# A change to a kernel

A Trainium2 kernel in raw Bass. Each change is traced through the code before it is run; then its result is given, and at the end why.

## The kernel

This version passes the check below. Parts that the changes do not touch are left out, as marked.

~~~python
from contextlib import ExitStack
import concourse.bass as bass
from concourse import mybir
F32 = mybir.dt.float32
F16 = mybir.dt.float16
BF16 = mybir.dt.bfloat16
I32 = mybir.dt.int32
I16 = mybir.dt.int16
ALU = mybir.AluOpType
ACT = mybir.ActivationFunctionType
AX = mybir.AxisListType
ENGINE = mybir.EngineType
P = 128
D = 128
HEADS = 8
CH = D // HEADS
ROW = HEADS * (CH + 1)
DE = 32
# ... lines 19 to 25 left out
STRIDE = 2 * IN_BANK
PAIRS = 4
AHEAD = 4
F16_SCALE = 4096.0
class Shapes:
    def __init__(self, n_nodes, n_edges):
        self.n = n_nodes
        self.nb = -(-n_nodes // P)
        self.last = n_nodes - (self.nb - 1) * P
        self.edges = n_edges
        self.tiles = -(-n_edges // P)
        self.quads = -(-self.tiles // 4)
        self.pairs = self.tiles // 2
# ... lines 39 to 41 left out
        self.cut = self.nc // 8
# ... lines 43 to 49 left out
        self.groups = -(-(self.pairs + self.nb - 1) // 2)
        self.padded = -(-self.groups // 16) * 16
    def rows(self, b):
# ... lines 53 to 55 left out
        self.sem, self.base, self.n = sem, base, 0
    def up(self, step=1):
        self.n += step
        return self.sem, step
    def at(self, value):
        return self.base + value
class Net:
    def __init__(self, nc, ctx, s, io, out):
        self.nc, self.ctx, self.s, self.io, self.out = nc, ctx, s, io, out
        self.psum = ctx.enter_context(nc.psum_tensor("psum", [P, 8, 512], F32))
# ... lines 66 to 69 left out
    def sb(self, scope, name, shape, dt=F32, side="left"):
        self.names += 1
        return scope.enter_context(self.nc.sbuf_tensor(f"{name}_{self.names}", shape, dt, side=side))
    def dram(self, name, shape, dt=F32):
        return self.nc.dram_tensor(name, shape, dt, kind="Internal").ap()
    def flag(self, name, gathers=False):
        if self.free[gathers]:
            sem, base = self.free[gathers].pop()
        else:
            self.names += 1
            sem, base = self.ctx.enter_context(self.nc.semaphore(f"{name}_{self.names}")), 0
        self.held.append((gathers, Signal(sem, base)))
        return self.held[-1][1]
# ... lines 83 to 89 left out
        _, values = self.nc.values_load_multi_w_load_instructions(
            row[:, lo:hi], engines=[engine], min_val=0, max_val=top,
            skip_runtime_bounds_check_because="the tables are clamped to this range on the chip")
        return list(values)
class Registers:
    def __init__(self, k, engine, row, n, top, at_once=8):
        self.k, self.engine, self.row, self.n, self.top, self.at_once = k, engine, row, n, top, at_once
# ... lines 97 to 102 left out
    def at(self, i):
        if i % self.at_once == 0:
            self.fill(i + self.at_once)
        return self.ready.pop(i)
# ... lines 107 to 124 left out
        self.src = k.sb(scope, name + "_src", [P, nch, self.width], I32)
# ... lines 126 to 130 left out
        io = self.k.io
# ... lines 132 to 164 left out
class CountTables:
    KEEP = 16
# ... lines 167 to 170 left out
        def sb(name, shape, dt=F32):
            return k.sb(scope, name, shape, dt, "right")
        self.key, self.low = sb("c_key", [P, n + 1], F16), sb("c_low", [P, n + 1], F16)
        self.words = STRIDE // 2 + 1
        self.place = sb("c_place", [1, s.strides, self.words], I32)
# ... lines 176 to 183 left out
        def sb(name, shape, dt=F32):
            return k.sb(scope, name, shape, dt)
        self.src, self.dst = sb("src_rows", [P, 2, kb, P], I32), sb("dst_rows", [P, 2, kb, P], I32)
# ... lines 187 to 193 left out
        self.before = sb("before", [P, kb, n], F16)
# ... lines 195 to 199 left out
        self.clear, self.pair, self.column = (sb(x, [1, s.strides], I32) for x in ("c_clear", "c_pair", "c_column"))
# ... lines 201 to 206 left out
        for rows in (self.src, self.dst):
            e.memset(rows[:, :, self.kb - 1, :], 0).then_inc(*self.blank.up())
    def sync(self, e):
        io, kb, last, tiles = self.k.io, self.kb, self.last, self.k.s.tiles
# ... lines 211 to 214 left out
        for rows, of, here in ((self.dst, io["dst_rows"], self.dst_here), (self.src, io["src_rows"], self.src_here)):
# ... lines 216 to 221 left out
    def vector(self, e):
# ... lines 223 to 229 left out
        for lo in range(0, n, tiles):
            few = min(n - lo, tiles)
# ... lines 232 to 269 left out
        for to, of in ((self.lows, self.iota), (self.keys, self.far)):
            e.tensor_copy(to[:, :, :], of[:, :].rearrange("p (n o) -> p n o", o=1)
                               .to_broadcast([P, of.shape[1], 2])).then_inc(*v.up())
        for c, (lo, hi) in enumerate(self.cuts):
            at, few = 4 * (c % 2), hi - lo
            cut, near = slice(lo, hi), self.near[:, c % 2, 0:few]
# ... lines 276 to 303 left out
        for to, more in ((self.clear, 1), (self.pair, PAIRS - 1)):
# ... lines 305 to 319 left out
    def tensor(self, e):
# ... lines 321 to 323 left out
        for c, (lo, hi) in enumerate(self.cuts):
            at, few = 4 * (c % 2), hi - lo
# ... lines 326 to 343 left out
def tables(k, c):
    s, io = k.s, k.io
# ... lines 346 to 349 left out
    with ExitStack() as scope:
        def sb(name, shape, dt=F32):
            return k.sb(scope, name, shape, dt)
        src_pairs, dst_pairs = (io[x].rearrange("(g k) e -> g (k e)", k=2) for x in ("src_rows", "dst_rows"))
        groups = Path(k, scope, "e", io["dst_last"], 2, src_pairs, dst_pairs, 7, s.nb, 2 * s.padded)
        en = groups.nch
        steps = en * P
        k.e_src = k.dram("e_src", (P, 4 * s.padded), I32)
        k.e_rel = k.dram("e_rel", (P, 4 * s.padded))
        k.e_rel_rows = k.dram("e_rel_rows", (s.padded, 2 * wide), I16)
        k.e_new = [k.dram(x, (s.padded, 2 * wide), BF16) for x in ("e_new_before", "e_new_behind")]
        k.e_rows = k.dram("e_rows", (3, steps))
        k.e_regs = k.dram("e_regs", (2, steps), I32)
# ... lines 363 to 366 left out
        e_first = sb("first", [P, en])
        srct, relt = sb("srct", [P, steps, 2], I32), sb("relt", [P, steps, 2])
        pair, rowf = sb("pair", [P, 2, en]), sb("rowf", [2 * en, P], I32)
# ... lines 370 to 381 left out
        new_ready, stored = k.flag("new_ready"), k.flag("stored")
        turns = []
        for q in range(en):
            for j in range(2):
                cut = slice(q * P, (q + 1) * P)
# ... lines 387 to 391 left out
        def place(i):
# ... lines 393 to 398 left out
        with k.nc.Block() as block:
            @block.vector
            def _(e):
# ... lines 402 to 418 left out
                e.tensor_scalar(key[:, :, :], rel[:, :, :], -1.0, float(P), ALU.max, ALU.min).then_inc(*v.up())
# ... lines 420 to 443 left out
            def _(e):
                c.tensor(e)
                e.wait_ge(ident_here.sem, ident_here.at(16))
                for i, (_, what) in enumerate(turns):
                    if i == 0:
                        e.wait_ge(edges_ready.sem, edges_ready.at(1))
                    if i == early:
                        e.wait_ge(new_ready.sem, new_ready.at(2))
                        e.wait_ge(rows_ready.sem, rows_ready.at(1))
                    if i >= 8:
                        e.wait_ge(moved.sem, moved.at(i - 7))
                    rows = what.shape[0]
                    e.transpose(place(i), what, k.ident[0:rows, 0:rows]).then_inc(*turned.up())
            @block.gpsimd
            def _(e):
                c.gpsimd(e)
                groups.gpsimd(e)
            @block.scalar
            def _(e):
                c.scalar(e)
            @block.sync
            def _(e):
# ... lines 466 to 479 left out
                e.dma_start(k.e_src, srct[:, 0:2 * s.padded, :].rearrange("p g k -> p (g k)")).then_inc(*stored.up(16))
                e.dma_start(k.e_rel, relt[:, 0:2 * s.padded, :].rearrange("p g k -> p (g k)")).then_inc(*stored.up(16))
                e.dma_start(k.e_regs.rearrange("a (c s) -> (a c) s", s=P), rowf[:, :]).then_inc(*stored.up(16))
                for q, r in chunks:
                    e.dma_start(rel_rows[q * P:q * P + r, :], rel16[0:r, q, :]).then_inc(*stored.up(16))
                for j in range(2):
                    e.wait_ge(new_ready.sem, new_ready.at(j + 1))
                    for q, r in chunks:
                        e.dma_start(new_rows[j][q * P:q * P + r, :], new16[0:r, j, q, :]).then_inc(*stored.up(16))
                e.wait_ge(moved.sem, moved.at(early + 1))
                e.dma_start(k.e_rows.rearrange("a (c s) -> (a c) s", s=P), rows3[:, :]).then_inc(*stored.up(16))
                e.wait_ge(stored.sem, stored.at(stored.n))
        k.stage_over()
def count_matrix(k, c, counts, room):
    s, w = k.s, k.s.w
    keep, ring, cols = c.KEEP, 3, s.nb * s.w
# ... lines 496 to 515 stand in the diff
                    for to, table, of in ((lows, c.lows, c.low), (keys, c.keys, c.key)):
                        wide_of = to.shape[3]
                        of_step = of[:, lo:lo + few].rearrange("p (n o i) -> p n o i", o=1, i=2)
                        every = table[:, :, :].rearrange("p (o v) i -> p o v i", o=1)
                        e.tensor_tensor(
                            to[:, q % ring, 0:few // 2, :, :], every.to_broadcast([P, few // 2, wide_of, 2]),
                            of_step.to_broadcast([P, few // 2, wide_of, 2]), ALU.is_equal).then_inc(*hots.up())
            @block.tensor
            def _(e):
                def clear(bank):
                    return e.matmul(bank, none[:, 0:P], none[:, 0:1], start=True, stop=True, skip_group_check=True)
                words = Registers(k, ENGINE.PE, c.place[0:1, :, :].rearrange("p a b -> p (a b)"),
# ... lines 528 to 533 left out
                for j in range(s.strides):
                    if j % AHEAD == 0:
                        of_strides = words.take(j * c.words)
                    place = of_strides[j % AHEAD * c.words:(j % AHEAD + 1) * c.words]
                    ahead = place[STRIDE // 2].with_bounds(min_val=0, max_val=PAIRS - 1)
                    if j >= 2:
                        e.wait_ge(copied.sem, copied.at(j - 1))
                    two = k.psum[:, bass.ds(2 * ahead, 2), :]
                    for i in range(2):
                        clear(two[:, i, 511:512])
                    if j % per == 0:
                        e.wait_ge(hots.sem, hots.at(2 * (j // per) + 2))
                    for i in range(j * STRIDE, min(s.csteps, (j + 1) * STRIDE)):
                        word = place[i // 2 - j * STRIDE // 2]
                        at = (word >> 16 if i % 2 else word & 0xffff).with_bounds(min_val=0, max_val=SLOT * 31)
                        hot = (slice(None), i // keep % ring, i % keep // 2, slice(None), i % 2)
# ... lines 550 to 553 left out
            def _(e):
# ... lines 555 to 560 left out
                for j in range(s.strides):
                    if j % 8 == 0:
                        out = outs.take(j)
                    pair = (out[j % 8] >> 16).with_bounds(min_val=0, max_val=PAIRS - 1)
# ... lines 565 to 570 left out
                    read_out(k.psum[:, bass.ds(2 * pair, 2), :], bass.ds(column, wide)).then_inc(*copied.up())
                e.wait_ge(counted.sem, counted.at(s.strides))
                for fill in range(s.fills - 2, s.fills):
                    e.wait_ge(copied.sem, copied.at(copied.n))
                    pair = 2 * (fill % PAIRS)
                    few = min(STRIDE, s.windows - fill * STRIDE)
                    read_out(k.psum[:, pair:pair + 2, :],
                                       slice(fill * wide, fill * wide + few * w), few).then_inc(*copied.up())
        k.stage_over()
class Norm:
# ... lines 581 to 609 left out
    def row(self, e, y, b, func):
# ... lines 611 to 618 left out
def layer0_sums(k, x_out, nodes, ht, counts):
    s, io = k.s, k.io
    nc, cut = s.nc, s.cut
    ring, parts = 3, 4
    wide = nc // parts
    qd = agg = x_out[:, :, :].rearrange("p b f -> p (b f)")[:, 0:nc]
    with ExitStack() as scope:
        def sb(name, shape, dt=F32):
            return k.sb(scope, name, shape, dt)
# ... lines 628 to 633 left out
        loaded, padded = k.flag("sums_loaded"), k.flag("sums_padded")
# ... lines 635 to 640 left out
            def _(e):
                e.wait_ge(padded.sem, padded.at(1))
                load_nodes(k, e, nodes, loaded)
                for to, what in ((w_msg[:, 0:D], io["L0_gnn_W_msg"]), (w_msg[:, D:D + 1], io["L0_gnn_W_att"][0:D, :]),
                                 (w_dst[:, :], io["L0_gnn_W_att"][D:2 * D, :]),
                                 (b_msg[:, :], io["L0_gnn_b_msg"].partition_broadcast(P)),
                                 (b_att[:, :], io["L0_gnn_b_att"].partition_broadcast(P))):
                    e.dma_start(to, what).then_inc(*loaded.up(16))
# ... lines 649 to 712 left out
def layer0_gates(k, x_out, nodes, ht):
    s, io, cut = k.s, k.io, k.s.cut
    agg = x_out[:, :, :].rearrange("p b f -> p (b f)")[:, 0:s.nc]
    new = nodes[:, :, :].rearrange("p b f -> p (b f)")
    with ExitStack() as scope:
        def sb(name, shape, dt=F32):
            return k.sb(scope, name, shape, dt)
# ... lines 720 to 724 left out
        products, gates, tanh_in, tanh, mixed = (k.flag(x) for x in (
# ... lines 726 to 729 left out
            def _(e):
                for to, what in ((w_ih[:, :], io["L0_gnn_W_ih_t"]), (w_hh[:, :], io["L0_gnn_W_hh_t"]),
                                 (cols[:, 0:3], io["L0_gnn_b_ih_t"]), (cols[:, 3:6], io["L0_gnn_b_hh_t"]),
                                 (cols[:, 6:7], k.column("L0_gnn_gamma")), (cols[:, 7:8], k.column("L0_gnn_beta"))):
                    e.dma_start(to, what).then_inc(*loaded.up(16))
            @block.tensor
            def _(e):
                e.wait_ge(loaded.sem, loaded.at(16 * 6))
                for c in range(8):
                    cs, g = slice(c * cut, (c + 1) * cut), c % 2
                    rb, zb, nb_, hb = (k.bank[4 * g + j][:, 0:cut] for j in range(4))
                    if c >= 2:
                        e.wait_ge(mixed.sem, mixed.at(c - 1))
                    for ps, j in ((rb, 0), (zb, 1)):
                        e.matmul(ps, w_ih[:, j * D:(j + 1) * D], agg[:, cs], start=True, stop=False).then_inc(*products.up())
                        e.matmul(ps, w_hh[:, j * D:(j + 1) * D], ht[:, cs], start=False, stop=True).then_inc(*products.up())
                    e.matmul(nb_, w_ih[:, 2 * D:], agg[:, cs], start=True, stop=True).then_inc(*products.up())
                    e.matmul(hb, w_hh[:, 2 * D:], ht[:, cs], start=True, stop=True).then_inc(*products.up())
# ... lines 748 to 805 left out
def add_turned(k, x_out, yt, old):
    s = k.s
    padded, loaded = k.flag("add_padded"), k.flag("add_loaded")
    turned, moved = k.flag("turned"), k.flag("moved")
    base = x_out if old is None else old
    with k.nc.Block() as block:
        if old is not None:
            @block.sync
            def _(e):
                e.wait_ge(padded.sem, padded.at(1))
                load_nodes(k, e, old, loaded)
        @block.vector
        def _(e):
            if old is not None:
                e.memset(old[:, s.nb - 1, :], 0.0).then_inc(*padded.up())
                e.memset(x_out[:, s.nb - 1, :], 0.0).then_inc(*padded.up())
                e.wait_ge(padded.sem, padded.at(2))
                e.wait_ge(loaded.sem, loaded.at(32))
            for b in range(s.nb):
                rows = s.rows(b)
                e.wait_ge(turned.sem, turned.at(b + 1))
                e.tensor_tensor(x_out[0:rows, b, :], k.bank[b % 8][0:rows, 0:P], base[0:rows, b, :], ALU.add).then_inc(*moved.up())
        @block.tensor
        def _(e):
            for b in range(s.nb):
                rows = s.rows(b)
                if b >= 8:
                    e.wait_ge(moved.sem, moved.at(b - 7))
                e.transpose(k.bank[b % 8][0:rows, 0:P], yt[:, b * P:b * P + rows], k.ident[:, :]).then_inc(*turned.up())
# ... lines 835 to 844 left out
        self.k, self.halves, self.rows = k, halves, rows
# ... lines 846 to 862 left out
def hop(k, e, counts, halves, hopped, freed, first):
    s = k.s
    for b in range(s.nb):
        rows, q = s.rows(b), first + b
# ... lines 867 to 872 left out
def layer1(k, x, rdeg, counts):
# ... lines 874 to 877 left out
    with ExitStack() as scope:
        def sb(name, shape, dt=F32):
            return k.sb(scope, name, shape, dt)
        halves = [sb("halves", [P, s.nb, 2 * D + 1], F16) for _ in range(2)]
        with ExitStack() as inner:
            rows = k.sb(inner, "hs", [P, s.nb, D])
            first = Halves(k, inner, x, halves[0], rows)
# ... lines 885 to 887 left out
                def _(e):
                    e.memset(halves[1][:, :, :], 0.0)
                @block.scalar
                def _(e):
                    first.scalar(e)
                @block.vector
                def _(e):
                    first.vector(e, v)
# ... lines 896 to 905 left out
            def _(e):
                for c, lo, hi in cuts:
                    if c >= 2:
                        e.wait_ge(part_summed.sem, part_summed.at(c - 1))
                    e.dma_start(part[:, c % 2, 0:hi - lo, :], by_row[:, lo:hi, :]).then_inc(*part_here[c % 2].up(16))
            @block.tensor
            def _(e):
                for n in range(3):
                    if n:
                        e.wait_ge(low.sem, low.at(n * s.nb))
                    hop(k, e, counts, halves[n % 2], hopped, means, n * s.nb)
# ... lines 917 to 966 left out
def layer2(k, x, rdeg, counts):
    s, io, cut = k.s, k.io, k.s.cut
    with ExitStack() as scope:
        def sb(name, shape, dt=F32):
            return k.sb(scope, name, shape, dt)
# ... lines 972 to 983 left out
                def _(e):
                    for j, name in enumerate(names):
                        e.dma_start(cols[:, j:j + 1], k.column("L2_gnn_" + name)).then_inc(*loaded.up(16))
                @block.scalar
                def _(e):
                    e.wait_ge(loaded.sem, loaded.at(16 * len(names)))
                    for j in range(2):
                        e.activation(fac[:, j, 0:1], cols[:, 4 * j + 3:4 * j + 4], ACT.Sqrt, bias=k.eps[:, 0:1]).then_inc(*roots.up())
                    h.scalar(e)
# ... lines 993 to 1017 left out
                def _(e):
                    for b in range(s.nb):
                        e.wait_ge(h.norm.rows_done.sem, h.norm.rows_done.at(b + 1))
                        if b >= 8:
                            e.wait_ge(moved.sem, moved.at(b - 7))
                        e.transpose(k.bank[b % 8][:, 0:P], rows_of[:, b, :], k.ident[:, :]).then_inc(*turned.up())
# ... lines 1024 to 1047 left out
                def _(e):
                    for b in range(s.nb):
                        r = s.rows(b)
                        e.wait_ge(hopped.sem, hopped.at(b + 1))
                        if b >= 2:
                            e.wait_ge(moved.sem, moved.at(b - 1))
                        e.activation(tmp[0:r, b % 2, 0, :], k.bank[b % 8][0:r, D:2 * D], ACT.Copy,
                                              scale=rdeg[0:r, b:b + 1]).then_inc(*lower.up())
# ... lines 1056 to 1078 left out
            def _(e):
                for j, name in enumerate(("W1", "W2", "W_self")):
                    e.dma_start(w[:, j, :], io[f"L2_gnn_{name}_t"]).then_inc(*loaded.up(16))
            @block.tensor
            def _(e):
                e.wait_ge(loaded.sem, loaded.at(48))
                for c in range(8):
                    cs, g = slice(c * cut, (c + 1) * cut), c % 2
                    p1, p2, p3 = (k.bank[4 * g + j][:, 0:cut] for j in range(3))
                    if c >= 2:
                        e.wait_ge(done.sem, done.at(c - 1))
                    e.matmul(p1, w[:, 0, :], mt[:, cs], start=True, stop=True).then_inc(*through.up())
                    e.matmul(p3, w[:, 2, :], ht[:, cs], start=True, stop=True).then_inc(*through.up())
                    e.wait_ge(relu.sem, relu.at(c + 1))
                    e.matmul(p2, w[:, 1, :], mid[:, g, 0, :], start=True, stop=True).then_inc(*through.up())
            @block.scalar
            def _(e):
                for c in range(8):
                    g = c % 2
                    if c >= 2:
                        e.wait_ge(done.sem, done.at(c - 1))
                    e.wait_ge(through.sem, through.at(3 * c + 1))
                    e.activation(mid[:, g, 0, :], k.bank[4 * g][:, 0:cut], ACT.Relu, bias=fac[:, 0, 1:2],
                                         scale=fac[:, 0, 0:1]).then_inc(*relu.up())
                    e.wait_ge(through.sem, through.at(3 * c + 2))
                    e.activation(mid[:, g, 1, :], k.bank[4 * g + 2][:, 0:cut], ACT.Identity,
                                        bias=fac[:, 1, 1:2], scale=1.0 / F16_SCALE).then_inc(*own.up())
            @block.vector
            def _(e):
                for c in range(8):
                    cs, g = slice(c * cut, (c + 1) * cut), c % 2
                    e.wait_ge(through.sem, through.at(3 * c + 3))
                    e.wait_ge(own.sem, own.at(c + 1))
                    e.scalar_tensor_tensor(mt[:, cs], k.bank[4 * g + 1][:, 0:cut], fac[:, 1, 0:1],
                                                   mid[:, g, 1, :], ALU.mult, ALU.add).then_inc(*done.up())
# ... lines 1114 to 1138 left out
def project(k, x, h, xr, own, w_e):
    s, io = k.s, k.io
    part = 5
    k.xl = k.dram("x_l", (s.n, ROW))
    with ExitStack() as scope:
        def sb(name, shape, dt=F32):
            return k.sb(scope, name, shape, dt)
# ... lines 1146 to 1153 left out
        stored, projected, kept = k.flag("x_l_stored"), k.flag("projected"), k.flag("kept")
        flat = [w[:, j, :, :].rearrange("p h c -> p (h c)") for j in range(3)]
        both = w[:, 0:2, :, :].rearrange("p j h c -> p (j h c)")
        with k.nc.Block() as block:
# ... lines 1158 to 1175 left out
            def _(e):
                outer.scalar(e)
                for b in range(s.nb):
                    outer.row(e, h[:, b, :], b, ACT.Relu)
                affine.scalar(e)
            @block.tensor
            def _(e):
                e.wait_ge(widened.sem, widened.at(3))
                e.matmul(k.bank[7][:, 0:ROW], k.edge_sum[:, 0:1].to_broadcast([P, P]), flat[2],
                                     start=True, stop=True).then_inc(*mean_sum.up())
                e.wait_ge(mean_sum.sem, mean_sum.at(2))
                affine.tensor(e)
                for b in range(s.nb):
                    e.wait_ge(affine.moved.sem, affine.moved.at(s.nb))
                    if b >= 8:
                        e.wait_ge(kept.sem, kept.at(2 * (b - 7)))
                    e.matmul(k.bank[b % 8][:, 0:2 * ROW], ut[:, b * P:(b + 1) * P], both,
                                          start=True, stop=True).then_inc(*projected.up())
            @block.vector
            def _(e):
# ... lines 1196 to 1207 left out
                for j in range(4):
                    cut = slice(j * DE, (j + 1) * DE)
                    e.tensor_copy(w_e[cut, j, :], flat[2][cut, :]).then_inc(*v.up())
                e.wait_ge(mean_sum.sem, mean_sum.at(1))
                e.tensor_scalar(mean[:, :], k.bank[7][:, 0:ROW], 1.0 / s.edges, None, ALU.mult).then_inc(*mean_sum.up())
# ... lines 1213 to 1215 left out
                for b in range(s.nb):
                    e.wait_ge(projected.sem, projected.at(b + 1))
                    ps = k.bank[b % 8]
                    e.tensor_copy(xl[:, b, :], ps[:, 0:ROW]).then_inc(*kept.up())
                    e.tensor_copy(xr[:, b, :], ps[:, ROW:2 * ROW]).then_inc(*kept.up())
# ... lines 1221 to 1223 left out
                    zs, few = z[:, lo:b + 1, :], b + 1 - lo
# ... lines 1225 to 1228 left out
                    e.tensor_tensor(zs, zs, rows_of(mean, few), ALU.add).then_inc(*v.up())
# ... lines 1230 to 1232 left out
                    e.scalar_tensor_tensor(heads[:, :, :, 0:CH], heads[:, :, :, 0:CH], 0.0,
                                                    att_of(k, few), ALU.max, ALU.mult).then_inc(*v.up())
# ... lines 1235 to 1242 left out
        self.i, self.first, self.n = i, first, n
        self.over, self.two, self.lines = first + n, i % 2, n * HEADS
def batches(groups):
# ... lines 1246 to 1249 left out
    found, first = [], 0
# ... lines 1251 to 1254 left out
def schedule(plan, groups, lag, late):
    slots, u = [], 0
    while u < groups:
        t, due = len(slots), []
        while u < groups and len(due) < (2 if t >= late else 1) and t >= lag:
            if next(b for b in plan if b.first <= u < b.over).over + 6 > t:
# ... lines 1261 to 1263 left out
        slots.append(due)
    return slots
def attention(k, x, h, xr, w_e, acc):
    s, io, groups = k.s, k.io, k.s.groups
    steps = 2 * s.padded
    ring, slots, ahead, deep, lag = 28, 6, 4, 4, 22
# ... lines 1270 to 1275 left out
    plan = batches(groups)
    due = schedule(plan, groups, lag, groups - 32)
    due.append([])
    slot_of = {u: t for t, some in enumerate(due) for u in some}
    begun = {b.first: b for b in plan}
    def batch_at(t, piece):
        return next((b for b in plan if b.over + piece == t), None)
    def batch_of(g):
        return next(b for b in plan if b.first <= g < b.over)
    def scalar_hots(u):
        return 4 if slot_of[u] < groups - 2 else 2
    def vector_hots(u):
        return sum(4 - scalar_hots(i) for i in range(u + 1))
# ... lines 1289 to 1303 stand in the diff
        by_pair, begins = sb("by_pair", [1, 2, s.padded, 2]), sb("begins", [1, 2, s.padded])
        firsts = sb("firsts", [HEADS, s.padded, 2])
        line, chain, fresh = sb("line", [1, 2, HEADS, 17]), sb("chain", [1, 2, HEADS, 17]), sb("fresh", [1, 2, HEADS, 17])
        carry, taken = sb("carry", [P, 2]), sb("taken", [1, 2, P])
        fall, mask = sb("fall", [HEADS, 2, 3]), sb("mask", [HEADS, scaled])
        factor, is_first, others = sb("factor", [HEADS, scaled]), sb("is_first", [HEADS, P]), sb("others", [1, P])
        ones = sb("ones", [1, scaled])
        both, near_hot = sb("both", [P, deep, 4, wide]), sb("node_hot", [P, deep, 4, P])
        apart = sb("apart", [P, 2, 4, P])
        rows2 = sb("rows2", [P, 2, D])
# ... lines 1314 to 1320 stand in the diff
            "alpha_turned", "trials", "lines_here", "lines_kept", "chained"))
        carries_here, carried, tops, less, exps = (k.flag(q) for q in (
            "carries_here", "carried", "tops", "alpha_less", "alpha_exp"))
        back, weights = k.flag("turned_back"), k.flag("weights")
        spread, factors, filled, weighted = (k.flag(q) for q in ("spread", "factors", "filled", "weighted"))
        far, hot_scalar, hot_vector = k.flag("apart"), k.flag("hot_by_scalar"), k.flag("hot_by_vector")
        totals, added = k.flag("totals"), k.flag("added")
# ... lines 1328 to 1335 stand in the diff
            b = batch_of(u)
            return weight[:, b.two, :, u - b.first, lo:hi]
        with k.nc.Block() as block:
# ... lines 1339 to 1345 stand in the diff
                                 (rows2[:, 0, :], io["L3_gnn_bias"].partition_broadcast(P)),
# ... lines 1347 to 1376 stand in the diff
                e.wait_ge(own_here.sem, own_here.at(32))
            @block.gpsimd
            def _(e):
                e.wait_ge(loaded.sem, loaded.at(here))
                for g in range(groups):
                    r = g % slots
                    if g >= slots:
                        e.wait_ge(sums.sem, sums.at(g - slots + 1))
                    if g >= ring:
                        e.wait_ge(weighted.sem, weighted.at(g - ring + 1))
                    for j in range(4):
                        at = 4 * g + j
                        e.indirect_dma_start(
                            rows[:, g % ring, j * ROW:(j + 1) * ROW], None, k.xl,
                            bass.IndirectOffsetOnAxis(ap=src[:, at:at + 1], axis=0)).then_inc(*got[r].up(16))
# ... lines 1392 to 1406 stand in the diff
                    final.then_inc(*products.up())
                def turn_alpha(b):
                    e.wait_ge(alphas.sem, alphas.at(b.over))
                    if b.i:
                        e.wait_ge(weights.sem, weights.at(2 * b.i))
                    for j in range(4):
                        e.transpose(turn_bank[0:b.lines, j * P:(j + 1) * P], alpha[:, b.two, j, 0:b.n, :]
                                              .rearrange("p c h -> p (c h)"), k.ident[:, :]).then_inc(*turned.up())
                def turn_ends(b):
                    for j, at in enumerate((4 * P - 1, 0)):
                        e.wait_ge(trials.sem, trials.at(2 * b.i + j + 1))
                        e.transpose(misc[0:1, j * P:j * P + b.lines], trial[0:b.lines, j, at:at + 1],
                                                  k.ident[0:b.lines, 0:b.lines]).then_inc(*lines_here.up())
                def turn_carries(b):
                    e.wait_ge(chained.sem, chained.at(4 * b.i + 3))
                    for j in range(2):
                        e.transpose(misc[0:b.lines, 2 * P + j:2 * P + j + 1], taken[:, j, 0:b.lines],
                                                    k.ident[0:1, 0:1]).then_inc(*carries_here.up())
                def turn_weights(b):
                    e.wait_ge(exps.sem, exps.at(2 * b.i + 1))
                    e.wait_ge(less.sem, less.at(3 * b.i + 2))
                    for j in range(4):
                        e.transpose(turn_bank[:, j * P:j * P + b.lines], trial[0:b.lines, 1, j * P:(j + 1) * P],
                                            k.ident[0:b.lines, 0:b.lines]).then_inc(*back.up())
                    for j in range(4):
                        e.transpose(misc[:, j * P:j * P + b.lines], last[0:b.lines, j * P:(j + 1) * P],
                                            k.ident[0:b.lines, 0:b.lines]).then_inc(*back.up())
                def sum_rows(u):
# ... lines 1435 to 1446 left out
                    e.wait_ge(filled.sem, filled.at(u + 1))
                    e.wait_ge(weighted.sem, weighted.at(u + 1))
                    for j in range(4):
                        to = bank[:, j // 2 * wide:(j // 2 + 1) * wide]
# ... lines 1451 to 1457 stand in the diff
                        logits(t + 1)
                    for piece, turn in ((0, turn_alpha), (1, turn_ends), (2, turn_carries), (5, turn_weights)):
                        b = batch_at(t, piece)
# ... lines 1461 to 1465 left out
            def _(e):
                def keep_ends(b):
                    if b.i:
                        e.wait_ge(chained.sem, chained.at(4 * b.i))
                    for j in range(2):
# ... lines 1471 to 1473 left out
                        e.activation(mark, begins[:, j:j + 1, b.first:b.over].to_broadcast([1, HEADS, b.n]),
                                                   ACT.Copy).then_inc(*lines_kept.up())
                        e.wait_ge(lines_here.sem, lines_here.at(2 * b.i + 2))
                        e.activation(to, misc[0:1, j * P:j * P + b.lines]
                                                   .rearrange("p (c h) -> p h c", h=HEADS), ACT.Copy).then_inc(*lines_kept.up())
                def exponentials(b):
                    e.wait_ge(less.sem, less.at(3 * b.i + 1))
                    e.activation(trial[0:b.lines, 1, :], trial[0:b.lines, 1, :], ACT.Exp).then_inc(*exps.up())
                    e.wait_ge(less.sem, less.at(3 * b.i + 3))
                    e.activation(fall[:, b.two, 2:3], fall[:, b.two, 1:2], ACT.Exp).then_inc(*exps.up())
                def keep_weights(b):
                    if b.i >= 2:
                        e.wait_ge(weighted.sem, weighted.at(plan[b.i - 2].over))
                        e.wait_ge(filled.sem, filled.at(plan[b.i - 2].over))
# ... lines 1488 to 1508 left out
                for t in range(len(due)):
                    b = batch_at(t, 1)
                    if b:
                        keep_ends(b)
                    b = batch_at(t, 5)
# ... lines 1514 to 1517 left out
                    b = batch_at(t, 4)
# ... lines 1519 to 1521 left out
            def _(e):
# ... lines 1523 to 1529 left out
                e.wait_ge(v.sem, v.at(t))
                e.tensor_scalar(minus_rel[:, :], rel[:, :], -1.0, None, ALU.mult).then_inc(*ready.up())
                heads = k.ident[0:HEADS, 0:HEADS]
                e.tensor_copy(mask[:, 0:D].rearrange("p (h c) -> p h c", c=CH),
# ... lines 1534 to 1545 stand in the diff
                    if g >= 2:
                        e.wait_ge(alphas.sem, alphas.at(g - 1))
                    e.tensor_tensor(z[:, g % 2, :].rearrange("p (b f) -> p b f", b=2), pair_of(g),
                                            rows_at(g).rearrange("p (b f) -> p b f", b=2), ALU.add).then_inc(*sums.up())
# ... lines 1550 to 1553 left out
                def head_sums(g):
# ... lines 1555 to 1558 left out
                    e.tensor_reduce(alpha[:, b.two, :, g - b.first, :], z[:, g % 2, :].rearrange(
                        "p (v h c) -> p v h c", v=4, h=HEADS), AX.X, ALU.add).then_inc(*alphas.up())
                def scan(b, j, initial):
                    to, at, what = trial[0:b.lines, j, :], new[0:b.lines, b.two, j, :], turn_bank[0:b.lines, :]
# ... lines 1563 to 1565 left out
                def scan_alone(b):
                    e.wait_ge(turned.sem, turned.at(4 * b.i + 4))
                    e.wait_ge(new_here[b.two].sem, new_here[b.two].at(new_rows(b)))
# ... lines 1569 to 1572 left out
                def scan_ends(b):
# ... lines 1574 to 1579 left out
                    for j in range(2):
# ... lines 1581 to 1583 left out
                        e.tensor_copy(taken[:, j, 0:b.lines].rearrange("p (c h) -> p h c", h=HEADS), what).then_inc(*chained.up())
                    e.tensor_copy(line[:, 0, :, 0], chain[:, 0, :, b.n]).then_inc(*chained.up())
                def scan_all(b):
                    e.wait_ge(carries_here.sem, carries_here.at(2 * b.i + 2))
                    e.tensor_copy(carry[0:b.lines, :], misc[0:b.lines, 2 * P:2 * P + 2]).then_inc(*v.up())
# ... lines 1589 to 1591 left out
                    for j in range(2):
                        scan(b, j, carry[0:b.lines, j:j + 1]).then_inc(*tops.up())
                def below_top(b):
                    top = trial[0:b.lines, 0, :]
                    e.wait_ge(tops.sem, tops.at(3 * b.i + 2))
                    e.tensor_tensor(top, top, trial[0:b.lines, 1, :], ALU.max).then_inc(*tops.up())
                    e.wait_ge(tops.sem, tops.at(3 * b.i + 3))
                    e.tensor_tensor(trial[0:b.lines, 1, :], turn_bank[0:b.lines, :], top, ALU.subtract).then_inc(*less.up())
                    e.tensor_tensor(fall[:, b.two, 0:1], carry[0:HEADS, 0:1], trial[0:HEADS, 0, 0:1], ALU.subtract).then_inc(*v.up())
                    t = v.n
                    e.scalar_tensor_tensor(last[0:b.lines, :], new[0:b.lines, b.two, 1, :], 0.0, top,
                                                   ALU.is_lt, ALU.mult).then_inc(*less.up())
                    e.wait_ge(v.sem, v.at(t))
                    e.scalar_tensor_tensor(fall[:, b.two, 1:2], new[0:HEADS, b.two, 0, 0:1], 0.0,
                                                   fall[:, b.two, 0:1], ALU.is_equal, ALU.mult).then_inc(*less.up())
                def spread_fall(b):
# ... lines 1608 to 1610 left out
                    e.tensor_scalar(is_first[:, :], iota[0:HEADS, :], node, None, ALU.is_equal).then_inc(*spread.up())
                    e.tensor_scalar(others[:, :], iota[0:1, :], node[0:1, :], None, ALU.not_equal).then_inc(*spread.up())
                    e.wait_ge(exps.sem, exps.at(2 * b.i + 2))
                    e.tensor_scalar(factor[:, :], mask[:, :], fall[:, b.two, 2:3], None, ALU.mult).then_inc(*spread.up())
                def weigh(u):
# ... lines 1616 to 1618 left out
                    for j in range(scalar_hots(u), 4):
                        e.tensor_scalar(near_hot[:, at, j, :], iota[:, :], rel[:, 4 * u + j:4 * u + j + 1],
                                                      None, ALU.is_equal).then_inc(*hot_vector.up())
# ... lines 1622 to 1668 left out
def feed_forward(k, x, h, acc, xr, own):
    s, io = k.s, k.io
# ... lines 1671 to 1674 left out
    with ExitStack() as scope:
        def sb(name, shape, dt=F32):
            return k.sb(scope, name, shape, dt)
# ... lines 1678 to 1682 left out
        rows = sb("ln_rows", [P, s.nb, D])
# ... lines 1684 to 1699 left out
            def _(e):
                for to, what in ((w1[:, :], io["L3_gnn_W1"]),
                                 (w2[:, :, :], io["L3_gnn_W2"].rearrange("(j k) f -> k j f", k=P)),
                                 (cols[:, 0:1], k.column("L3_gnn_ln2_g")), (cols[:, 1:2], k.column("L3_gnn_ln2_b")),
                                 (cols[:, 2:4], io["L3_gnn_b1_t"])):
                    e.dma_start(to, what).then_inc(*loaded.up(16))
                for p in range(parts):
                    lo, hi = p * per, min((p + 1) * per, s.nb - 1)
                    e.wait_ge(done.sem, done.at((p + 1) * per))
                    e.dma_start(k.out[lo * P:hi * P, :].rearrange("(b l) f -> l b f", l=P), x[:, lo:hi, :]).then_inc(*output.up(16))
                e.dma_start(k.out[full:s.n, :], x[0:s.last, s.nb - 1, :]).then_inc(*output.up(16))
                e.wait_ge(output.sem, output.at(16 * (parts + 1)))
# ... lines 1712 to 1823 left out
def layer3(k, x):
    s = k.s
    with ExitStack() as scope:
        def sb(name, shape, dt=F32):
            return k.sb(scope, name, shape, dt)
        h, xr, own = sb("h", [P, s.nb, D]), sb("x_r", [P, s.nb, ROW]), sb("own", [P, s.nb, HEADS])
        acc, w_e = sb("acc", [P, s.nb, D + 2 * HEADS]), sb("w_e", [P, 4, ROW])
# ... lines 1831 to 1851 left out
def layouts(inputs):
# ... lines 1853 to 1855 left out
    src, dst, edge = a.pop("src"), a.pop("dst"), a.pop("edge_attr_32")
# ... lines 1857 to 1859 left out
    src = np.concatenate([src, np.zeros(room, src.dtype)])
# ... lines 1861 to 1879 left out
def kernel(**inputs):
# ... lines 1881 to 1885 left out
    io = {name: nc.dram_tensor(name, a.shape, mybir.dt.from_np(a.dtype), kind="ExternalInput").ap()
# ... lines 1887 to 1891 left out
~~~

## The check

Each version is built for the chip and then run in the instruction-level simulator with its race detector on. The run must end, and the outputs must be finite and agree with the reference within bounds. A version can fail by a data race, a semaphore race, a deadlock, NaN or inf, wrong values, a read of memory that it has not written, or a refusal by the build. The simulator fills memory that was never written with NaN and refuses most reads of bytes that still belong to an earlier tile. The race detector takes semaphore waits and drains, with what follows from them, as order. Queue order serves between TensorE's matmuls and transposes, except in the row-tile case below; on another engine it does not order a compute instruction's write after an earlier compute instruction's read, whatever the distance. It also counts as data races, when nothing orders them, two engines on one PSUM bank and 32-partition quadrant, reads included; two matmuls from different row tiles of one tiling mode into one bank and quadrant; and two Pool instructions in which different Q7 cores both read or both write the same 16 partitions, the cores being counted from each operand's start partition. A wait on an engine's compute instruction covers its earlier compute instructions. Most reads of SBUF or PSUM bytes last written under another tensor's name are refused, padding included.

## Change 1, to the kernel above

~~~diff
--- before.py
+++ after.py
@@ -496,20 +496,57 @@
     wide = STRIDE * w
     per = keep // STRIDE
     chunks = -(-s.csteps // keep)
+    half = P // 2
+    fours = -(-s.groups // 4)
+    k.e_edges = k.dram("e_edges", (fours, P, 4, P))
     with ExitStack() as scope:
         def sb(name, shape, dt=F32):
             return k.sb(scope, name, shape, dt)
         lows = room.bitcast(F16)[:, 0:ring * keep * P].rearrange("p (r n v i) -> p r n v i", r=ring, n=keep // 2, i=2)
         keys = sb("keys", [P, ring, keep // 2, cols, 2], F16)
         none = sb("none", [P, 512], F16)
+        pairs, at_row = sb("pairs", [P, 2 * s.groups], I32), sb("at_row", [P, s.groups], I32)
+        row, staged = sb("row", [P, 16]), sb("staged", [P, 8, P])
         consts, hots, cleared, counted, copied = (k.flag(x) for x in (
             "count_constants", "hots", "cleared", "counted", "copied"))
+        pairs_here, rows_known, stored = k.flag("pairs_here"), k.flag("rows_known"), k.flag("edges_stored")
+        staged_here = [k.flag("edges_staged", True) for _ in range(2)]
         flat = k.psum[:, :, :].rearrange("p b n -> p (b n)")
+        def of_four(q):
+            return min(4, s.groups - 4 * q)
         with k.nc.Block() as block:
+            @block.sync
+            def _(e):
+                e.dma_start(pairs[:, :], k.e_regs[0, 0:2 * s.groups].partition_broadcast(P)).then_inc(*pairs_here.up(16))
+                for j in range(2):
+                    e.dma_start(row[j * half:(j + 1) * half, :], k.io["c_step"][0:half, :]).then_inc(*pairs_here.up(16))
+                for q in range(fours):
+                    few = of_four(q)
+                    e.wait_ge(staged_here[q % 2].sem, staged_here[q % 2].at(64 * (q // 2) + 16 * few))
+                    e.dma_start(k.e_edges[q, :, 0:few, :], staged[:, q % 2 * 4:q % 2 * 4 + few, :]).then_inc(*stored.up(16))
+                e.wait_ge(stored.sem, stored.at(stored.n))
+            @block.gpsimd
+            def _(e):
+                e.wait_ge(rows_known.sem, rows_known.at(2))
+                edge_rows = k.io["edge_t"].rearrange("q r e -> (q r) e")
+                for g in range(s.groups):
+                    at, two = g % 8, g // 4 % 2
+                    if g >= 8 and g % 4 == 0:
+                        e.wait_ge(stored.sem, stored.at(16 * (g // 4 - 1)))
+                    e.indirect_dma_start(
+                        staged[:, at, :], None, edge_rows,
+                        bass.IndirectOffsetOnAxis(ap=at_row[:, g:g + 1], axis=0)).then_inc(*staged_here[two].up(16))
             @block.vector
             def _(e):
                 e.memset(none[:, :], 0.0).then_inc(*consts.up())
                 for q in range(chunks):
+                    if q == ring:
+                        e.wait_ge(pairs_here.sem, pairs_here.at(48))
+                        for j in range(2):
+                            cut = slice(j * half, (j + 1) * half)
+                            e.tensor_scalar(
+                                at_row[cut, :], pairs[cut, :].rearrange("p (g v) -> p g v", v=2)[:, :, j],
+                                float(half), row[cut, 0:1], ALU.mult, ALU.add).then_inc(*rows_known.up())
                     lo, few = q * keep, min(keep, s.csteps + s.csteps % 2 - q * keep)
                     if q >= ring:
                         e.wait_ge(counted.sem, counted.at(min(s.strides, (q - ring + 1) * per)))
@@ -1289,15 +1326,15 @@
     def adds(u):
         return 2 * (u + 1) + sum(b.first <= u for b in plan)
     def new_rows(b):
-        return 16 * 2 * sum(a.n for a in plan if a.two == b.two and a.i <= b.i)
+        return 16 * 2 * sum(a.two == b.two and a.i <= b.i for a in plan)
     with ExitStack() as scope:
         def sb(name, shape, dt=F32):
             return k.sb(scope, name, shape, dt)
-        src, regs = sb("src", [P, 4 * s.padded], I32), sb("regs", [1, 2, steps], I32)
+        src, regs = sb("src", [P, 4 * s.padded], I32), sb("regs", [1, steps], I32)
         place, iota = sb("place", [P, 16]), sb("iota", [P, P])
         rel, minus_rel = sb("rel", [P, 4 * s.padded]), sb("minus_rel", [P, 4 * s.padded])
-        rows, edges = sb("rows", [P, ring, 4 * ROW]), sb("edges", [P, slots, P])
-        rel_row, hot = sb("rel_row", [P, slots, 4 * P], I16), sb("hot", [P, 2, 4 * P])
+        rows, edges = sb("rows", [P, ring, 4 * ROW]), sb("edges", [P, 8, P])
+        rel_row, hot = sb("rel_row", [P, 8, 4 * P], I16), sb("hot", [P, 2, 4 * P])
         z, alpha = sb("z", [P, 2, 4 * ROW]), sb("alpha", [P, 2, 4, 16, HEADS])
         new, trial, last = sb("new", [P, 2, 2, 4 * P], BF16), sb("trial", [P, 2, 4 * P]), sb("last", [P, 4 * P])
         weight = sb("weight", [P, 2, 4, 16, 2 * HEADS])
@@ -1314,7 +1351,7 @@
         v, s_own = k.flag("attention_vector"), k.flag("attention_scalar")
         loaded, ready, own_here = k.flag("attention_loaded"), k.flag("attention_ready"), k.flag("own_rows_here")
         got = [k.flag("rows_got", True) for _ in range(slots)]
-        edge_here, rel_here = ([k.flag(q) for _ in range(slots)] for q in ("edges_here", "rel_here"))
+        edge_here, rel_here = ([k.flag(q) for _ in range(2)] for q in ("edges_here", "rel_here"))
         new_here = [k.flag("new_here") for _ in range(2)]
         hots, products, sums, leaky, alphas = (k.flag(q) for q in ("hots", "logit_products", "sums", "leaky", "alphas"))
         turned, trials, lines_here, lines_kept, chained = (k.flag(q) for q in (
@@ -1328,8 +1365,13 @@
         turn_bank, misc = k.bank[4], k.bank[5]
         def lap(g):
             return 16 * (g // slots + 1)
+        def load(g):
+            q = g // 4
+            return q % 2, 16 * (q // 2 + 1)
         def pair_of(g):
             return k.psum[:, 2 * (g % 2):2 * (g % 2) + 2, 0:2 * ROW]
+        def by_head(j, b):
+            return k.e_new[j][b.first:b.over, :].rearrange("c (o e) -> c o e", o=1).to_broadcast([b.n, HEADS, 4 * P])
         def rows_at(g):
             return rows[:, g % ring, :]
         def weight_of(u, lo, hi):
@@ -1339,7 +1381,7 @@
             @block.sync
             def _(e):
                 for to, what in ((src[:, :], k.e_src), (place[:, :], io["c_step"]), (rel[:, :], k.e_rel),
-                                 (regs[:, :, :], k.e_regs[:, 0:steps].rearrange("(o a) n -> o a n", o=1)),
+                                 (regs[:, :], k.e_regs[1:2, 0:steps]),
                                  (iota[:, :], io["c_iota"].partition_broadcast(P)),
                                  (by_pair[:, :, :, :], k.e_rows[0:2, 0:steps].rearrange("(o a) (n v) -> o a n v", o=1, v=2)),
                                  (firsts[:, :, :].rearrange("p n v -> p (n v)"), k.e_rows[2, 0:steps].partition_broadcast(HEADS)),
@@ -1347,30 +1389,23 @@
                                  (rows2[:, 1, :], io["L3_gnn_b2"].partition_broadcast(P))):
                     e.dma_start(to, what).then_inc(*loaded.up(16))
                 e.wait_ge(loaded.sem, loaded.at(here))
-                pair = Registers(k, ENGINE.SP, regs[0:1, 0, :], 2 * groups, s.pairs)
-                pairs_t = io["edge_t"].rearrange("q (v r) e -> (q v) r e", v=2)
-                def fetch(g):
-                    r, old = g % slots, g - slots
-                    two = pair.at(2 * g), pair.at(2 * g + 1)
-                    if old >= 0:
-                        e.wait_ge(products.sem, products.at(old + 1))
-                    for j, at in enumerate(two):
-                        e.dma_start(edges[j * P // 2:(j + 1) * P // 2, r, :], pairs_t[bass.ds(at, 1), :, :]
-                                                    .rearrange("o r e -> (o r) e")).then_inc(*edge_here[r].up(16))
-                    if old >= 0:
-                        e.wait_ge(hots.sem, hots.at(old + 1))
-                    e.dma_start(rel_row[:, r, :], k.e_rel_rows[g, :].partition_broadcast(P)).then_inc(*rel_here[r].up(16))
-                for g in range(groups):
-                    b = batch_at(g, -1)
-                    if b:
-                        if b.i >= 2:
-                            e.wait_ge(less.sem, less.at(3 * (b.i - 1)))
-                        for j in range(2):
-                            for c in range(b.n):
-                                at = slice(HEADS * c, HEADS * (c + 1))
-                                e.dma_start(
-                                    new[at, b.two, j, :], k.e_new[j][b.first + c, :].partition_broadcast(HEADS)).then_inc(*new_here[b.two].up(16))
-                    fetch(g)
+                def fetch(q):
+                    few, at = min(4, groups - 4 * q), q % 2 * 4
+                    if q >= 2:
+                        e.wait_ge(products.sem, products.at(4 * (q - 1)))
+                    e.dma_start(edges[:, at:at + few, :], k.e_edges[q, :, 0:few, :]).then_inc(*edge_here[q % 2].up(16))
+                    if q >= 2:
+                        e.wait_ge(hots.sem, hots.at(4 * (q - 1)))
+                    e.dma_start(rel_row[:, at:at + few, :], k.e_rel_rows[4 * q:4 * q + few, :]
+                                                   .partition_broadcast(P)).then_inc(*rel_here[q % 2].up(16))
+                for q in range(-(-groups // 4)):
+                    for b in plan:
+                        if -(-(b.over - 5) // 4) == q:
+                            if b.i >= 2:
+                                e.wait_ge(less.sem, less.at(3 * (b.i - 1)))
+                            for j in range(2):
+                                e.dma_start(new[0:b.lines, b.two, j, :], by_head(j, b)).then_inc(*new_here[b.two].up(16))
+                    fetch(q)
                 e.wait_ge(products.sem, products.at(groups))
                 e.dma_start(xr[:, 0:s.nb - 1, :], k.xl[0:full, :].rearrange("(b l) f -> l b f", l=P)).then_inc(*own_here.up(16))
                 e.dma_start(xr[0:s.last, s.nb - 1, :], k.xl[full:s.n, :]).then_inc(*own_here.up(16))
@@ -1392,15 +1427,16 @@
             @block.tensor
             def _(e):
                 def logits(g):
-                    r, two, pair = g % slots, g % 2, pair_of(g)
+                    two, pair = g % 2, pair_of(g)
+                    which, value = load(g)
                     node_rows = [xr[:, bass.ds(block_of.at(2 * g + j), 1), :].rearrange("p o f -> p (o f)") for j in range(2)]
                     e.wait_ge(hots.sem, hots.at(g + 1))
-                    e.wait_ge(edge_here[r].sem, edge_here[r].at(2 * lap(g)))
+                    e.wait_ge(edge_here[which].sem, edge_here[which].at(value))
                     if g >= 2:
                         e.wait_ge(sums.sem, sums.at(g - 1))
                     for j in range(4):
                         if j % 2 == 0:
-                            e.matmul(pair[:, j // 2, :], edges[:, r, :], w_e[:, j:j + 2, :].rearrange("p j f -> p (j f)"),
+                            e.matmul(pair[:, j // 2, :], edges[:, g % 8, :], w_e[:, j:j + 2, :].rearrange("p j f -> p (j f)"),
                                      start=True, stop=False)
                         final = e.matmul(pair[:, j // 2, j % 2 * ROW:(j % 2 + 1) * ROW], hot[:, two, j * P:(j + 1) * P],
                                          node_rows[j // 2], start=False, stop=j % 2 == 1)
@@ -1451,7 +1487,7 @@
                         final = e.matmul(to, near_hot[:, at, j, :], both[:, at, j, :], start=j % 2 == 0, stop=j % 2 == 1)
                     final.then_inc(*totals.up())
                 e.wait_ge(loaded.sem, loaded.at(here))
-                block_of = Registers(k, ENGINE.PE, regs[0:1, 1, :], 2 * groups, s.nb - 1)
+                block_of = Registers(k, ENGINE.PE, regs[0:1, :], 2 * groups, s.nb - 1)
                 logits(0)
                 for t in range(len(due)):
                     if t + 1 < groups:
@@ -1534,12 +1570,13 @@
                                    heads.rearrange("p (h o) -> p h o", o=1).to_broadcast([HEADS, HEADS, CH])).then_inc(*v.up())
                 e.tensor_copy(mask[:, D:], heads).then_inc(*v.up())
                 e.wait_ge(v.sem, v.at(v.n))
-                block_of = Registers(k, ENGINE.DVE, regs[0:1, 1, :], 2 * groups, s.nb - 1)
+                block_of = Registers(k, ENGINE.DVE, regs[0:1, :], 2 * groups, s.nb - 1)
                 def one_hots(g):
-                    e.wait_ge(rel_here[g % slots].sem, rel_here[g % slots].at(lap(g)))
+                    which, value = load(g)
+                    e.wait_ge(rel_here[which].sem, rel_here[which].at(value))
                     if g >= 2:
                         e.wait_ge(products.sem, products.at(g - 1))
-                    e.tensor_scalar(hot[:, g % 2, :], rel_row[:, g % slots, :], place[:, 0:1], None, ALU.is_equal).then_inc(*hots.up())
+                    e.tensor_scalar(hot[:, g % 2, :], rel_row[:, g % 8, :], place[:, 0:1], None, ALU.is_equal).then_inc(*hots.up())
                 def add_rows(g):
                     e.wait_ge(products.sem, products.at(g + 1))
                     e.wait_ge(got[g % slots].sem, got[g % slots].at(4 * lap(g)))
~~~

### Trace

1. Hunks in the diff's order.
- `count_matrix` gains DRAM `k.e_edges` and SBUF `pairs`, `at_row`, `row`, `staged` (8 slots). It gains signals `pairs_here`, `rows_known`, `stored` and two `staged_here`, plus a sync stream, a gpsimd stream and two vector instructions at `q == ring`.
- `new_rows` now counts 32 per batch of one parity. `regs` shrinks to one row; `edges` and `rel_row` grow to 8 slots.
- `edge_here` and `rel_here` become two signals each instead of six.
- `load(g)` gives a parity and a value; `by_head` gives a broadcast source.
- The attention sync stream loads four groups at a time and drops its register-driven pair DMAs.
- `logits`, both `block_of` tables and `one_hots` follow the new slots and signals.

2. Row numbers. Previously the source was `pairs_t[bass.ds(at, 1), :, :]`, with `edge_t` split as `q (v r) e -> (q v) r e`, so pair number A covers flat rows 64A to 64A+63. Now `at_row[cut, :]` is `pairs * 64 + row[cut, 0:1]`. `row` receives `c_step[0:half, :]` in both halves. If column 0 of `c_step` is the partition number, as its use against `rel_row` implies, partition 70 gets 64·A₁ + 6. The slice `[:, :, j]` picks pair 2g+j, as before. The product goes through fp32, exact below 2^24. The operands are one SBUF tensor and a `[64,1]` fp32 scalar on the same start partition, 0 or 64, which is legal. The row numbers close.

3. `pairs_here`: three DMAs, one wait at 48. That is the full total, so no partial count can satisfy it early. `e_regs` was written in `tables`, which waits on `stored.at(stored.n)` before the stage ends. `rows_known.at(2)` waits on the second vector instruction, which covers the first. These close provided `chunks > 3`; the sizes are left out, though the passing code's `q >= ring` branch suggests more chunks than slots.

4. `staged_here`. Groups 0..3 write slots 0..3 on signal 0, groups 4..7 write slots 4..7 on signal 1. The sync stream waits for 64 on signal 0 at q=0, 64 on signal 1 at q=1, and 128 on signal 0 at q=2. Could a gather of group 8 add to signal 0 before the q=0 wait passes? Group 8 is issued only after `stored` reaches 16. Nothing adds to `stored` until sync has passed the q=0 wait and issued a store. Group 8's increments are therefore ordered behind the wait. The last trip uses `16 * few`, the exact total issued. This signal closes.

5. `stored`. The sync loop is: wait `staged_here[q % 2]`, then `dma_start(k.e_edges[q...], staged[...])` with `stored.up(16)`. There is no wait on `stored` inside the loop, only `stored.at(stored.n)` after it. The gpsimd stream waits `stored.at(16 * (g // 4 - 1))` when `g >= 8 and g % 4 == 0`.
First reuse, g=8: the wait is for 16, meant as "store 0 has finished reading slots 0..3". Before this wait gpsimd has already issued groups 4..7, so `staged_here[1]` can reach 64 and sync can issue store 1 while store 0 is in flight. Both add to one semaphore.
Can store 1's increments meet the wait? The Trainium skill's DMA page says up to 16 engines finish independently, each posting +1, and that completion is not FIFO per issuing engine. It warns about two DMAs in flight sharing one semaphore: a wait for an earlier count can be filled by the later DMA's early engines. For example, 10 from store 0 and 6 from store 1 make 16.

6. Does another chain order store 0 before store 1? Store 1 waits only on `staged_here[1]`, fed by gathers 4..7. Those need only `rows_known`; the test `g >= 8` excludes them from any wait on `stored`. No chain exists.
Middle trip, g=12: the wait is for 32, meant for stores 0 and 1. Groups 8..11 are already issued, so store 2 can be in flight and contribute. The same holds on later trips until the loop ends. Group 8's gather then writes `staged[:, 0, :]`, which store 0 may still be reading. The memory hazard is a consequence of the ambiguous wait.

7. Attention `edge_here` and `rel_here`. Block q uses parity q%2 with one DMA per signal. Block 2 waits `products.at(4)`, so groups 0..3 are done, and each waited on `edge_here[0]` at 16 first. It then waits `hots.at(4)`, so `rel_here[0]` was likewise consumed. `load(11)` gives parity 0, value 32, matching the second DMA there. Slots `g % 8` match `q % 2 * 4 + g % 4`. These are separated properly, unlike `stored`.

8. `new_here`. Two DMAs per batch give 32, matching `new_rows`. Parity reuse waits `less.at(3 * (b.i - 1))`, all three increments of batch b.i-2 and of those before it. The trigger `ceil((b.over - 5) / 4) == q` starts at a group between over-5 and over-2, against over-1 before. For `over = groups` it is at most `ceil(groups / 4) - 1`, so the last batch is loaded. With a batch of 16 ending at 48, q is 11 and the wait needs work around slots 16..21, whose groups come from earlier blocks. No cycle shows; the batch sizes are left out.

9. `by_head` has shape `[n, 8, 512]` against a destination `[8n, 512]`. Counts and order agree, c outside head, matching lines `8c + h`. Whether the builder accepts the unequal rank is not printed, so no finding rests on it. The `rel_row` load is `[P, few, 512]` on both sides, and the `edges` load `[P, few, P]`.

10. Remaining points. `e_edges` is written before `count_matrix` ends, under the full-total wait, and only `0:few` of its last block is read. Both `block_of` users now read `regs[0:1, :]`, filled from row 1 of `e_regs`, the block row. The removed six-slot edge waits have their replacements in step 7. The added SBUF in attention is 1 KiB for `edges` and 2 KiB for `rel_row`, against the removed half of `regs`; the `count_matrix` total cannot be formed.

11. Weighing. Index arithmetic, attention signals and batch loading close on the printed lines. The fault is the intermediate wait on `stored` at g=8, which increments of store 0 and store 1 can both meet, and it repeats on later reuses. The overwrite of `staged` is the same fault seen in memory, but the ambiguous wait comes first. The forecast is a semaphore race in `count_matrix`.

Verdict before the run: it fails with a semaphore race (chance of passing: 13 in 100).

### Result

The version failed with a semaphore race.

~~~text
SemaphoreRace: SP (I-533) increments semaphore 116:c_src_here_77 from 80 to 96 and is not ordered after Pool (I-668)'s wait for it >= 80, which can be met by SP (I-531) (incremented it to 80) and also by this update: on hardware the wait may pass after either.
~~~

## Trying a fix

Step 5 found this. SP I-533 is store 1, raising semaphore 116, the reused one behind `stored`, from 80 to 96. I-531 is store 0, which makes 80. Pool I-668 is the g=8 wait, `stored.at(16)`, so the base is likely 64.

~~~diff
--- before.py
+++ after.py
@@ -524,4 +524,6 @@
                     few = of_four(q)
                     e.wait_ge(staged_here[q % 2].sem, staged_here[q % 2].at(64 * (q // 2) + 16 * few))
+                    if q:
+                        e.wait_ge(stored.sem, stored.at(16 * q))
                     e.dma_start(k.e_edges[q, :, 0:few, :], staged[:, q % 2 * 4:q % 2 * 4 + few, :]).then_inc(*stored.up(16))
                 e.wait_ge(stored.sem, stored.at(stored.n))
~~~

Store q is now issued only after stores 0 to q-1 have landed, so its increments follow those that every Pool wait on `stored` counts, and the race closes at each reuse. Store q-1 needs nothing from store q, so no cycle arises, and no semaphore or SBUF is added. The remaining risk is a second fault in attention, where batch sizes are left out and the earlier `new` loads could stall or race. Chance of passing: 84 in 100.

The patched version passed the check.

The pass confirms that order between the stores closes the race. Strictly, store q's increments follow those counted by each Pool wait that does not count store q itself; a later wait counts store q too. The patched version was not run on a chip. The patch cures the fault with more order than needed: no two stores overlap now, though adjacent ones use different halves of `staged`. "I-533 is store 1" and "I-531 is store 0" are likely readings, since the message names no source line. Other printed signals need no mending, and the loads into `new` passed unchanged.

## Why change 1 failed

The deciding rule is in the message, and the Trainium skill's page on DMA bandwidth and descriptors agrees: engines finish independently, so a count on a shared semaphore does not name the DMA that landed. An increment that a wait did not count is safe if it is ordered after that wait, or after the increments that the wait counted.

Before the change there was no staging in `count_matrix`; the attention loads had one `edge_here` signal per slot, and a slot was refilled after `products.at(old + 1)`.

By that page a chip would be exposed too: gather 8 could overwrite `staged[:, 0, :]` while store 0 still reads it (not run).

The trace in hindsight. The forecast was right. Steps 5 and 6 decided it, and both hold.

Step 2 rested on a guess about column 0 of `c_step`, step 3 on an unseen `chunks`, and step 8 on unseen batch sizes.

The patched version keeps those lines, so its pass settles these three in the simulator. It also settles the rank doubt on `by_head` in step 9, the slot and signal reuse in step 7, and the space total left open in step 10.

To carry over. When several DMAs share a semaphore, check each intermediate wait on it for increments that it does not count. Each must be ordered after the wait, or after the increments that the wait counts. For a double-buffered store, waiting for the store before it gives that order. So does a semaphore for each half, where a half is stored again only after the wait on its previous store.
